# A change to a kernel

A Trainium2 kernel in raw Bass. Each change is traced through the code before it is run; then its result is given, and at the end why.

## The inputs

From the reference program:

~~~python
kernel_name = 'mk_gnn_preln_d4_gnn_r32_34ef06'
~~~

The reference program's inputs, by name, type and shape:

~~~text
x: float32 [3125, 256]
src: int32 [53125]
dst: int32 [53125]
edge_attr_4: float32 [53125, 4]
edge_attr_64: float32 [53125, 64]
L0_gnn_gamma: float32 [256]
L0_gnn_beta: float32 [256]
L0_gnn_W1: float32 [256, 256]
L0_gnn_a_src1: float32 [4, 64]
L0_gnn_a_dst1: float32 [4, 64]
L0_gnn_b1: float32 [256]
L0_gnn_W2: float32 [256, 256]
L0_gnn_a_src2: float32 [8, 32]
L0_gnn_a_dst2: float32 [8, 32]
L0_gnn_b2: float32 [256]
L0_gnn_Wu: float32 [512, 256]
L0_gnn_bu: float32 [256]
L1_gnn_mlp_w: float32 [5, 512, 256]
L1_gnn_mlp_b: float32 [5, 256]
L1_gnn_ew1: float32 [5, 1, 128]
L1_gnn_ew2: float32 [5, 3, 128]
L1_gnn_bn_g: float32 [5, 256]
L1_gnn_bn_b: float32 [5, 256]
L2_gnn_W: float32 [256, 256]
L2_gnn_b: float32 [256]
L3_gnn_W1: float32 [256, 576]
L3_gnn_b1: float32 [256]
L3_gnn_W2: float32 [256, 256]
L3_gnn_b2: float32 [256]
L3_gnn_W_ih: float32 [768, 256]
L3_gnn_b_ih: float32 [768]
L3_gnn_W_hh: float32 [768, 256]
L3_gnn_b_hh: float32 [768]
~~~

## The kernel

This version passes the check below. Parts that the changes do not touch are left out, as marked.

~~~python
from contextlib import ExitStack
import numpy as np
import concourse.bass as bass
from concourse import mybir
F32 = mybir.dt.float32
F16 = mybir.dt.float16
BF16 = mybir.dt.bfloat16
I32 = mybir.dt.int32
U32 = mybir.dt.uint32
ALU = mybir.AluOpType
ACT = mybir.ActivationFunctionType
AX = mybir.AxisListType
ET = mybir.EngineType
P = 128
N = 3125
NT = -(-N // P)
NP = NT * P
D = 256
E = 53125
CH = -(-E // P)
EP = CH * P
GR = 110
NB = 4
S = GR * NB
# ... lines 25 to 28 left out
HW = 16
HD = 512
# ... lines 31 to 33 left out
ZF = 2000
PLAN_CHUNKS = 15
# ... lines 36 to 44 stand in the diff
W = 400
NC = NP // W
assert NC * W == NP and NC % 2 == 0
PT = 5
# ... lines 49 to 51 left out
BLANK = 5
# ... lines 53 to 56 left out
        self.engine, self.semaphore, self.base, self.n = engine, semaphore, 0, 0
    def did(self, instruction):
        instruction.then_inc(self.semaphore, 1)
        self.n += 1
        return self.n
    def need(self, n):
        self.engine.wait_ge(self.semaphore, self.base + n)
    def link(self, instruction):
        self.need(self.did(instruction))
# ... lines 66 to 72 left out
def looped(engine, rounds, work):
    work(0)
    with engine.Fori(1, rounds) as i:
        work(i)
# ... lines 77 to 79 left out
    _, values = nc.values_load_multi_w_load_instructions(
        table[0:1, bass.ds(at, count)], engines=[engine], min_val=0, max_val=top,
        skip_runtime_bounds_check_because="the table is clamped to this range when it is made")
    return values
def program(nc, a, out):
    top = ExitStack()
    with top:
        def sb(name, shape, dt, ctx=top):
            return ctx.enter_context(nc.sbuf_tensor(name, shape, dt))
        def ps(name, shape, dt, ctx):
            return ctx.enter_context(nc.psum_tensor(name, shape, dt))
        def sem(name, over_stages=False):
            handle = nc.alloc_semaphore(name=name)
            (lasting if over_stages else of_stage).append(handle)
            return handle
# ... lines 95 to 100 left out
        def dram(name, shape, dt):
            return nc.dram_tensor(name, shape, dt, kind="Internal").ap()
# ... lines 103 to 110 left out
        ones = sb("ones", [P, P], F32)
        iota_bf = sb("iota_bf", [P, P], BF16)
        ident_bf = sb("ident_bf", [P, P], BF16)
        deg = sb("deg", [P, NT], F32)
# ... lines 115 to 122 stand in the diff
        F_sb = sb("F_sb", [P, NT, 4], F32)
# ... lines 124 to 128 left out
        tab = sb("tab", [P, NT, 2 * HW], F32)
# ... lines 130 to 136 stand in the diff
        attr4_step = sb("attr4_step", [P, S, 4], F32, early)
        self_s = sb("self_s", [P, NT, HW], F32, early)
        step_dram = dram("step_dram", [S], I32)
# ... lines 140 to 146 stand in the diff
        count_dram = dram("count_dram", [KD + P, 1], F32)
        by_src = dram("by_src", [NP, NP], F16)
        with ExitStack() as ctx:
            iota_i = sb("iota_i", [P, P], I32, ctx)
            pidx_i = sb("pidx_i", [P, 1], I32, ctx)
            dst_i = sb("dst_i", [HP, HJ], I32, ctx)
# ... lines 153 to 163 left out
            with nc.Block() as block:
                @block.sync
                def _(sp):
                    sp.dma_start(dst_i[:], a["dst"][0:E].rearrange("(p j) -> p j", p=HP)).then_inc(dst_in, 16)
                    sp.dma_start(x_sb[:], a["x"].rearrange("(t p) d -> p t d", p=P)).then_inc(x_in, 16)
                    sp.wait_ge(zeros_ready, 1)
                    whole = count_dram[0:KD, :].rearrange("(z p f) o -> z p (f o)", z=NZ, p=P)
                    with sp.Fori(0, NZ) as z:
# ... lines 172 to 182 stand in the diff
                def _(dve):
# ... lines 184 to 260 left out
                def _(dve):
                    made.extend(norm_vector(dve, name, source))
                @block.scalar
                def _(act):
                    norm_root(act, *made)
# ... lines 266 to 271 left out
        with ExitStack() as ctx:
# ... lines 273 to 297 left out
            before = sb("before", [GR, NB, P], F32, ctx)
            after = sb("after", [GR, NB, P], F32, ctx)
            last_row = sb("last_row", [GR, NB, P], F32, ctx)
            ends = sb("ends", [1, 2], F32, ctx)
# ... lines 302 to 312 left out
            with nc.Block() as block:
# ... lines 314 to 367 left out
                def _(dve):
# ... lines 369 to 423 left out
                    own = iota_row[0:GR].unsqueeze(1).broadcast_to(flat)
# ... lines 425 to 440 left out
                def _(act):
                    norm_root(act, *norms[0])
                    apply_tiles(x_sb, h0, h0_ready)
                    norm_root(act, *norms[1])
        with ExitStack() as ctx:
# ... lines 446 to 464 left out
            with nc.Block() as block:
                @block.sync
                def _(sp):
                    for k in range(2):
                        sp.dma_start(wall[:, k, 0:256], a["W1"][k * P:(k + 1) * P, :]).then_inc(w_in, 16)
                        sp.dma_start(wall[:, k, 256:512], a["W2"][k * P:(k + 1) * P, :]).then_inc(w_in, 16)
                    for n, (one, two) in enumerate((("a_src1", "a_src2"), ("a_dst1", "a_dst2"))):
                        for c, name in enumerate((one, two)):
                            row = a[name].rearrange("h c -> (h c)")
                            sp.dma_start(arep[:, n, c * 256:(c + 1) * 256], row.partition_broadcast(P)).then_inc(w_in, 16)
                    sp.dma_start(gb[:, :, 0], a["gamma"].rearrange("(k p) -> p k", k=2)).then_inc(w_in, 16)
                    sp.dma_start(gb[:, :, 1], a["beta"].rearrange("(k p) -> p k", k=2)).then_inc(w_in, 16)
                @block.vector
                def _(dve):
                    o = Order(dve, w_order)
                    dve.wait_ge(w_in, 160)
                    for k in range(2):
                        for n in range(2):
# ... lines 483 to 485 left out
                            at = HD + n * HW
# ... lines 487 to 505 left out
                def _(act):
                    act.wait_ge(dvar, 1)
                    nc.scalar.activation(dinv[:], dsmall[:, 1, :], ACT.Sqrt).then_inc(droot, 1)
# ... lines 509 to 526 left out
                def _(act):
                    for t in range(NT):
                        if t >= 2:
                            act.wait_ge(zT_ps, t - 1)
                        nc.scalar.activation(zs[:, t % 2, :], h0[:, t, :], ACT.Identity, bias=shift[:, t:t + 1],
                                             scale=rstd[:, t:t + 1]).then_inc(z_ready, 1)
# ... lines 533 to 571 left out
                def _(sp):
                    for t in range(NT):
                        u = t % 5
                        sp.wait_ge(score_out, t + 1)
                        sp.dma_start(att_dram[t * P:(t + 1) * P, :], orow[:, u, :]).then_inc(row_out[u], 16)
                        sp.dma_start(score_dram[t * P:(t + 1) * P, :], srow[:, u, :]).then_inc(row_out[u], 16)
                    for u in range(5):
                        sp.wait_ge(row_out[u], 32 * R)
# ... lines 580 to 596 left out
        with ExitStack() as ctx:
            top_acc = sb("top_acc", [P, NT, SROW], F32, ctx)
            idx = [sb(f"idx{q}", [P, 4], I32, ctx) for q in range(2)]
# ... lines 600 to 607 left out
            prior = sb("prior", [P, 4], F32, ctx)
# ... lines 609 to 618 left out
            (idx_ready, turned_in, run_ready, run_turned, rhs_ready, tops, added, place_ready, slots_ready, placed, a_order, keys_used,
             places_free, self_in, own_in, loops) = (sem("a_" + x) for x in (
                 "idx_ready", "turned_in", "run_ready", "run_turned", "rhs_ready", "tops", "added", "place_ready", "slots_ready", "placed",
                 "order", "keys_used", "places_free", "self_in", "own_in", "loops"))
            with nc.Block() as block:
# ... lines 624 to 632 stand in the diff
                            sp.wait_ge(keys_used, g + 1)
# ... lines 634 to 643 left out
                def _(act):
                    def indices(g, q):
                        nc.scalar.copy(idx[q][:], src_step[:, bass.ds(g * 4, 4)]).then_inc(idx_ready, 1)
                    def work(j, q, i):
# ... lines 648 to 650 left out
                        nc.scalar.copy(place[q][:], place_all[:, bass.ds(j * 4, 2)]).then_inc(slots_ready, 1)
# ... lines 652 to 660 left out
                def _(pool):
                    def gather(q, u):
                        nc.gpsimd.indirect_dma_start(
                            score_g[q][:, u, :], None, score_dram,
                            bass.IndirectOffsetOnAxis(ap=idx[q][:, u:u + 1].bitcast(U32), axis=0)).then_inc(scores_in[q], 16)
                    def work(j, q, i):
                        ahead = not is_last(j, 2)
                        if ahead:
                            pool.wait_ge(rhs_ready, j + 1)
                            pool.wait_ge(idx_ready, j + 3)
                            pool.nop().then_inc(waits_passed, 1)
                        for n in range(2):
# ... lines 673 to 678 left out
                            pool.nop().then_inc(places_free if n == 0 else waits_passed, 1)
# ... lines 680 to 776 left out
        with ExitStack() as ctx:
            with ExitStack() as inner:
                idx = [sb(f"b_idx{q}", [P, 4], I32, inner) for q in range(2)]
# ... lines 780 to 798 left out
                with nc.Block() as block:
                    @block.sync
                    def _(sp):
                        with sp.Fori(0, G4 // 2) as i:
                            for q in range(2):
                                sp.wait_ge(hotT_ready, i * 2 + q + 1)
                                sp.nop().then_inc(waits_passed, 1)
                                sp.dma_start(dl_rep[q][:], dl_dram[bass.ds((i * 2 + q) * 4, 4), :].partition_broadcast(P)).then_inc(rep_in[q], 16)
                    @block.scalar
                    def _(act):
                        def indices(g, q):
                            nc.scalar.copy(idx[q][:], src_step[:, bass.ds(g * 4, 4)]).then_inc(idx_ready, 1)
                        def slots(g, q):
                            nc.scalar.copy(number[q][:], number_all[:, bass.ds(g * 4 + 2, 2)])
                            nc.scalar.copy(place[q][:], place_all[:, bass.ds(g * 4 + 2, 2)]).then_inc(slots_ready, 1)
# ... lines 814 to 836 left out
                    def _(pool):
                        def gather(q, u):
                            nc.gpsimd.indirect_dma_start(
                                row_g[q][:, u, :], None, att_dram,
                                bass.IndirectOffsetOnAxis(ap=idx[q][:, u:u + 1].bitcast(U32), axis=0)).then_inc(rows_in[q], 16)
                        def work(j, q, i):
                            ahead = not is_last(j, 2)
                            if ahead:
                                pool.wait_ge(idx_ready, j + 3)
                            for n in range(2):
                                if ahead:
                                    for u in (2 * n, 2 * n + 1):
                                        pool.wait_ge(msg_ready, j * 4 + u + 1)
                                        pool.nop().then_inc(waits_passed, 1)
# ... lines 851 to 854 left out
                                pool.nop().then_inc(places_free if n == 0 else waits_passed, 1)
                                nc.gpsimd.indirect_dma_start(
                                    count_dram, bass.IndirectOffsetOnAxis(ap=place[q][:, n:n + 1].bitcast(U32), axis=0),
                                    number[q][:, n:n + 1], None, compute_op=ALU.add).then_inc(placed, 16)
                        for q in range(2):
                            pool.wait_ge(idx_ready, q + 1)
                            for u in range(4):
                                gather(q, u)
                        rounds(pool, work)
                        pool.wait_ge(placed, G4 * 32)
                    @block.tensor
                    def _(pe):
                        def look_up(g, q, tiles):
                            pe.wait_ge(hotT_ready, g + 3)
# ... lines 869 to 884 left out
                        def pair_of(i, last):
                            tiles = read_registers(nc, step_table, i * 8 + 4, 4 if last else 8, ET.PE, NT - 1)
                            work(i * 2, 0, i, tiles[0:4])
                            work(i * 2 + 1, 1, i, tiles[4:8])
# ... lines 889 to 894 left out
                    def _(dve):
# ... lines 896 to 906 left out
                        def weigh(g, q, u):
                            TT(msg[q][:, u, :].rearrange("p (h c) -> p h c", h=HW), row_g[q][:, u, 0:HD].rearrange("p (h c) -> p h c", h=HW),
                               weight[q][:, u, :].unsqueeze(2).broadcast_to([P, HW, HD // HW]), ALU.mult).then_inc(msg_ready, 1)
                        def add_sums(g, q, u, tiles):
                            dve.wait_ge(sums_ready, g * 4 + u + 1)
                            dve.wait_ge(added, g * 4 + u + 1)
                            own = acc[:, bass.ds(tiles[u], 1), 0:HD].rearrange("p o s -> p (o s)")
                            TT(own, own, p_out[u][:], ALU.add).then_inc(added, 1)
                        def add_weights(g, q, u, tiles):
                            own = acc[:, bass.ds(tiles[u], 1), HD:].rearrange("p o s -> p (o s)")
# ... lines 917 to 985 left out
            with ExitStack() as inner:
# ... lines 987 to 992 left out
                cnt = [sb(f"cnt{q}", [P, HALF], F32, inner) for q in range(2)]
# ... lines 994 to 1001 stand in the diff
                own_tile = sb("own_tile", [P, EJ], F32, inner)
                run_place = sb("run_place", [P, EJ], F32, inner)
                place_sum = sb("place_sum", [P, EJ], F32, inner)
# ... lines 1005 to 1010 left out
                tile_i = sb("tile_i", [NT, 1], I32, inner)
                steps_bc = sb("steps_bc", [NT, P], F32, inner)
# ... lines 1013 to 1019 stand in the diff
                halves = [sem(f"c_halves{q}") for q in range(2)]
                p_val = [ps(f"p_val{v}", [P, 4, P], F32, inner) for v in range(2)]
                p_uni = [ps(f"p_uni{v}", [P, D], F32, inner) for v in range(2)]
# ... lines 1023 to 1025 left out
                with nc.Block() as block:
                    @block.gpsimd
                    def _(pool):
                        nc.gpsimd.iota(edge_i[:], pattern=[[1, EJ]], base=0, channel_multiplier=EJ).then_inc(iotas_made, 1)
                        nc.gpsimd.iota(iota_s[:], pattern=[[1, S]], base=0, channel_multiplier=0).then_inc(iotas_made, 1)
# ... lines 1031 to 1037 stand in the diff
                        def load(t, q):
                            rows = count_dram[bass.ds(t * (P * NP), P * NP), :].rearrange("(p f) o -> p (f o)", p=P)
                            sp.dma_start(cnt[q][:], rows[:, q * HALF:(q + 1) * HALF]).then_inc(cnt_in[q], 16)
                        def store(t, q):
                            sp.wait_ge(halves[q], t + 1)
                            sp.nop().then_inc(waits_passed, 1)
# ... lines 1044 to 1055 left out
                    def _(dve):
                        s = Order(dve, s_order)
                        TT, TS = nc.vector.tensor_tensor, nc.vector.tensor_scalar
                        def count_by_tile():
                            s.did(TS(tri_ex[:], iota_row[0:NT, 0:NT], pidx[0:NT, 0:1], None, ALU.is_gt))
                            s.did(TS(tri_in[:], iota_row[0:NT, 0:NT], pidx[0:NT, 0:1], None, ALU.is_ge))
# ... lines 1062 to 1072 stand in the diff
                            s.did(TS(place_sum[:], edge_f[:], float(S * P - E + 1), None, ALU.add))
                            s.link(TS(own_tile[:], edge_f[:], float(E), None, ALU.is_ge))
                            s.link(TT(place_sum[:], place_sum[:], own_tile[:], ALU.mult))
                            for t in range(NT):
                                s.link(TS(own_tile[:], src_tile[:], float(t), None, ALU.is_equal))
# ... lines 1078 to 1080 left out
                        def place_tiles():
                            dve.wait_ge(count_sums, 1)
# ... lines 1083 to 1089 left out
                            dve.wait_ge(count_sums, 2)
                            s.did(nc.vector.scalar_tensor_tensor(offset[:], few[:, 64:64 + NT], float(P), offset[:], ALU.mult, ALU.add))
                            s.link(nc.vector.tensor_copy(tile_n[:, 2:3], few[0:NT, 96:97]))
# ... lines 1093 to 1099 stand in the diff
                            s.link(TT(run_place[:], run_place[:], own_tile[:], ALU.mult))
                            s.link(TT(place_sum[:], place_sum[:], run_place[:], ALU.add))
# ... lines 1102 to 1109 left out
                        with dve.Fori(0, R) as i:
# ... lines 1111 to 1123 left out
                            for u in range(5):
                                t = i * 5 + u
                                dve.wait_ge(uni_ready, t + 1)
                                own = x_sb[:, bass.ds(t, 1), :].rearrange("p o d -> p (o d)")
                                TT(own, own, p_uni[u % 2][:], ALU.add).then_inc(x_added, 1)
# ... lines 1129 to 1138 left out
                    def _(act):
# ... lines 1140 to 1143 left out
                        def round_of(i):
# ... lines 1145 to 1148 left out
                            for u in range(5):
                                act.wait_ge(val_turned, 5 + i * 5 + u + 1)
                                nc.scalar.copy(valT[:, u], p_val[u % 2][:]).then_inc(valT_ready, 1)
# ... lines 1152 to 1154 left out
                    def _(pe):
                        pe.wait_ge(counts_ready, 1)
                        nc.tensor.matmul(few[:, 0:NT], upper[:], per_part[:], start=True, stop=True)
                        nc.tensor.matmul(few[0:NT, 32:33], per_part[:], ones[:, 0:1], start=True, stop=True).then_inc(count_sums, 1)
                        pe.wait_ge(steps_ready, 1)
# ... lines 1160 to 1166 stand in the diff
                                t = i * 5 + u
# ... lines 1168 to 1183 left out
        with ExitStack() as ctx:
            hT = sb("hT", [P, 2, NP], F32, ctx)
# ... lines 1186 to 1188 left out
            wslot = sb("wslot", [P, 4, D], F32, ctx)
# ... lines 1190 to 1197 stand in the diff
            bn_raw = sb("bn_raw", [P, 2, NC, 6], F32, ctx)
            bn_mv = sb("bn_mv", [P, 2, 2], F32, ctx)
            bn_rs = sb("bn_rs", [P, 4, 2], F32, ctx)
            dinv_dram = dram("dinv_dram", [NP], F32)
            p_hi = [ps(f"p_hi{m}", [P, W], F32, ctx) for m in range(2)]
# ... lines 1203 to 1207 left out
            s_turned, s_taken, s_in, s_applied = sem("s_turned"), sem("s_taken"), sem("s_in"), sem("s_applied")
            with nc.Block() as block:
                @block.scalar
                def _(act):
                    apply_tiles(x_sb, h1, s_applied)
                @block.sync
                def _(sp):
                    sp.dma_start(dinv_dram.rearrange("(t p) -> p t", p=P), dinv[:]).then_inc(s_in, 16)
                    sp.wait_ge(s_in, 16)
                    sp.dma_start(dinv_rep[:], dinv_dram.partition_broadcast(P)).then_inc(s_in, 16)
                    for n, name in enumerate(("mlp_b", "bn_g", "bn_b")):
                        for m in range(2):
                            sp.dma_start(bn_tab[:, :, n, m], a[name].rearrange("l (m p) -> m p l", m=2)[m]).then_inc(s_in, 16)
                    sp.wait_ge(s_in, 16 * 8)
# ... lines 1222 to 1244 left out
            (turned, rest_ready, high_ready, low_ready, sums, low_out, agg_ready, news, new_ready, chunk_used, scales_ready,
# ... lines 1246 to 1252 stand in the diff
            def load_chunk(sp, l, i, q):
                sp.wait_ge(chunk_used, l * NC + i * 2 + q + 1)
                sp.nop().then_inc(waits_passed, 1)
# ... lines 1256 to 1271 left out
            def sum_up(dve, l, c):
                for m in range(2):
                    dve.wait_ge(low_out, l * (2 * NC) + c * 2 + m + 1)
                    part = aggT[:, m, bass.ds(c * W, W)]
                    nc.vector.tensor_tensor(part, p_hi[m][:], low_sb[m][:], ALU.add).then_inc(halfway, 1)
                    dve.wait_ge(halfway, l * (2 * NC) + c * 2 + m + 1)
                    nc.vector.tensor_tensor(part, part, dinv_rep[:, bass.ds(c * W, W)], ALU.mult).then_inc(agg_ready, 1)
            with nc.Block() as block:
                @block.sync
                def _(sp):
                    with sp.Fori(0, LAYERS) as l:
# ... lines 1283 to 1285 left out
                        sp.nop().then_inc(waits_passed, 1)
# ... lines 1287 to 1289 left out
                        with sp.Fori(1, NC // 2) as i:
                            for q in range(2):
                                load_chunk(sp, l, i, q)
# ... lines 1293 to 1330 stand in the diff
                    def layer_product(l, c):
# ... lines 1332 to 1368 left out
                def _(act):
                    act.nop().then_inc(new_ready, 2)
                    def take_new(l, c):
                        act.wait_ge(news, l * (2 * NC) + c * 2 + 2)
                        act.nop().then_inc(waits_passed, 1)
# ... lines 1374 to 1376 left out
                    def norm_piece(piece):
                        own = slice(piece * PT * P, (piece + 1) * PT * P)
# ... lines 1379 to 1452 left out
                def _(pe):
                    for t in range(NT):
                        if t >= 2:
                            pe.wait_ge(s_taken, 2 * NT + t - 1)
                        for m in range(2):
                            k = nc.tensor.transpose(p_turn[t % 2][:, m, :], hT[:, m, t * P:(t + 1) * P], ident[:])
                        k.then_inc(s_turned, 1)
                @block.vector
                def _(dve):
                    for t in range(NT):
                        dve.wait_ge(s_turned, 2 * NT + t + 1)
                        nc.vector.tensor_tensor(x_sb[:, t, :].rearrange("p (m d) -> p m d", m=2), x_sb[:, t, :].rearrange("p (m d) -> p m d", m=2),
                                                p_turn[t % 2][:], ALU.add).then_inc(s_taken, 1)
        end_stage()
        with ExitStack() as ctx:
# ... lines 1468 to 1473 left out
            rows = [sb(f"g_rows{q}", [P, NP], F16, ctx) for q in range(2)]
# ... lines 1475 to 1492 left out
                def _(sp):
                    sp.dma_start(gw[:], a["L2_W"].rearrange("(k p) d -> p k d", k=2)).then_inc(g_in, 16)
                    sp.dma_start(g_brow[:], a["L2_b"].partition_broadcast(P)).then_inc(g_in, 16)
# ... lines 1496 to 1516 left out
                def _(act):
                    apply_tiles(x_sb, hx, applied)
                    for t in range(NT + 1):
                        if t < NT:
                            act.wait_ge(hw_ready, t + 1)
                            nc.scalar.copy(hw_parts[:, t, 0, :], hx[:, t, :]).then_inc(high_ready, 1)
                        if t > 0:
                            act.wait_ge(rest_ready, t)
                            nc.scalar.mul(hw_parts[:, t - 1, 1, :], rest[(t - 1) % 2][:], LO).then_inc(low_ready, 1)
# ... lines 1526 to 1550 left out
            with nc.Block() as block:
# ... lines 1552 to 1556 left out
                def _(sp):
                    def load(t, q, i):
                        sp.wait_ge(blocks, t * 5 + 5)
                        sp.nop().then_inc(waits_passed, 1)
                        sp.dma_start(rows[q][:], by_src[bass.ds(t * P, P), :]).then_inc(rows_in[q], 16)
                    source_tiles(sp, load)
                    load(NT - 1, 0, 0)
# ... lines 1564 to 1593 left out
                def _(act):
                    def low_sums(t, q, i):
                        act.wait_ge(conv_ready, t + 1)
                        act.wait_ge(x_added, t + 1)
                        nc.scalar.mul(low_sb[q][:], p_conv[q][:, 1, :], 1.0 / LO).then_inc(low_out, 1)
                    source_tiles(act, low_sums)
                    low_sums(NT - 1, 0, 0)
                @block.vector
                def _(dve):
# ... lines 1603 to 1610 left out
                    def finish(t, q):
                        dve.wait_ge(low_out, t + 1)
                        o.link(nc.vector.tensor_tensor(sum_sb[q][:], p_conv[q][:, 0, :], low_sb[q][:], ALU.add))
                        own = x_sb[:, bass.ds(t, 1), :].rearrange("p o d -> p (o d)")
# ... lines 1615 to 1625 left out
        with ExitStack() as ctx:
# ... lines 1627 to 1632 left out
            with ExitStack() as inner:
                row_part = sb("row_part", [P, NT, D], F32, inner)
                attr_w = sb("attr_w", [P, 2, D], F32, inner)
                with ExitStack() as inmost:
# ... lines 1637 to 1643 left out
                    with nc.Block() as block:
# ... lines 1645 to 1657 left out
                        def _(pool):
                            nc.gpsimd.memset(attr_w[:], 0.0).then_inc(w_zero, 1)
                            nc.gpsimd.memset(agg_sum[:], 0.0).then_inc(w_zero, 1)
# ... lines 1661 to 1684 left out
                        def _(act):
                            apply_tiles(x_sb, h3, applied)
                            for t in range(NT):
                                act.wait_ge(products, t + 1)
                                nc.scalar.copy(col_part[:, t, :], p_parts[t % 2][1][:]).then_inc(col_ready, 1)
                        @block.vector
                        def _(dve):
# ... lines 1692 to 1696 left out
                            for t in range(NT):
                                if t + 1 < NT:
                                    take(t + 1)
# ... lines 1700 to 1706 stand in the diff
                turn_hot = [sb(f"turn_hot{q}", [P, 4, P], BF16, inner) for q in range(2)]
# ... lines 1708 to 1710 left out
                local = [sb(f"m_local{q}", [P, 4], F32, inner) for q in range(2)]
# ... lines 1712 to 1715 left out
                (idx_ready, turn_hot_ready, sum_hot_ready, hotT_ps, attrT_ps, turned_sb, pre_done, pre_added, msg_ready, sums_ready,
                 added, local_ready) = (sem("e_" + x) for x in (
# ... lines 1718 to 1720 left out
                ends_in = [sem(f"e_ends_in{q}") for q in range(2)]
                attrs_in = [sem(f"e_attrs_in{q}") for q in range(2)]
                with nc.Block() as block:
                    @block.sync
                    def _(sp):
                        def load(g, q, i):
                            sp.wait_ge(idx_ready, g + 1)
                            sp.wait_ge(local_ready, g + 1)
# ... lines 1729 to 1736 stand in the diff
                        looped(sp, G4 // 2, pair_of)
                    @block.gpsimd
                    def _(pool):
                        def gather(g, q):
                            pool.wait_ge(idx_ready, g + 3)
                            pool.wait_ge(pre_added, g + 1)
                            pool.nop().then_inc(waits_passed, 1)
                            for u in range(4):
                                nc.gpsimd.indirect_dma_start(
                                    col_rows[q][:, u, :], None, col_dram,
                                    bass.IndirectOffsetOnAxis(ap=idx[q][:, u:u + 1].bitcast(U32), axis=0)).then_inc(rows_in[q], 16)
                        def pair_of(i):
                            gather(i * 2, 0)
                            gather(i * 2 + 1, 1)
                        looped(pool, G4 // 2, pair_of)
                    @block.tensor
                    def _(pe):
                        pe.nop().then_inc(attrT_ps, 2)
                        def turn(g, q, i):
                            pe.wait_ge(attrs_in[q], i * 16 + 16)
# ... lines 1757 to 1783 left out
                        def pair_of(i):
                            tiles = read_registers(nc, by_src_table, i * 8 + 4, 8, ET.PE, NT - 1)
                            products(i * 2 + 1, 1, i, tiles[0:4])
                            turn(i * 2 + 2, 0, i + 1)
                            add_up(i * 2, 0)
                            products(i * 2 + 2, 0, i + 1, tiles[4:8])
                            turn(i * 2 + 3, 1, i + 1)
                            add_up(i * 2 + 1, 1)
# ... lines 1792 to 1799 left out
                    def _(act):
                        act.nop().then_inc(idx_ready, 2)
                        def prepare(g, q, i):
# ... lines 1803 to 1809 stand in the diff
                            nc.scalar.copy(attrT[q][:], p_attrT[:])
                            act.wait_ge(hotT_ps, g + 1)
                            nc.scalar.copy(hotT[q][:], p_hotT[:]).then_inc(turned_sb, 1)
# ... lines 1813 to 1815 left out
                        def pair_of(i):
                            finish(i * 2, 0)
                            prepare(i * 2 + 2, 0, i + 1)
                            finish(i * 2 + 1, 1)
                            prepare(i * 2 + 3, 1, i + 1)
# ... lines 1821 to 1826 left out
                    def _(dve):
# ... lines 1828 to 1830 left out
                        dve.nop().then_inc(local_ready, 2)
                        def choose(g, q, i):
# ... lines 1833 to 1839 stand in the diff
                            for u in range(4):
                                r = TS(turn_hot[q][:, u, :], iota_bf[:], local[q][:, u:u + 1], None, ALU.is_equal)
                            r.then_inc(turn_hot_ready, 1)
                        def choose_again(q, u):
                            return TS(sum_hot[q][:, u, :], iota_row[:], local[q][:, u:u + 1], None, ALU.is_equal)
# ... lines 1845 to 1852 left out
                        def add_sums(g, q, tiles, ahead):
                            for u in range(4):
# ... lines 1855 to 1857 left out
                                own = agg_sum[:, bass.ds(tiles[u], 1), :].rearrange("p o d -> p (o d)")
                                TT(own, own, p_sum[u // 2][:, u % 2, :], ALU.add).then_inc(added, 1)
# ... lines 1860 to 1867 left out
                        def pair_of(i):
                            tiles = read_registers(nc, by_src_table, i * 8, 8, ET.DVE, NT - 1)
                            work(i * 2, 0, i, tiles[0:4])
                            work(i * 2 + 1, 1, i, tiles[4:8])
# ... lines 1872 to 1882 left out
                        dve.wait_ge(added, S + 4)
# ... lines 1884 to 1912 left out
            with nc.Block() as block:
                @block.sync
                def _(sp):
                    sp.dma_start(w2[:], a["m_W2T"].rearrange("(k p) d -> p k d", k=2)).then_inc(u_in, 16)
                    sp.dma_start(wi[:], a["m_W_ihT"].rearrange("(k p) d -> p k d", k=2)).then_inc(u_in, 16)
                    sp.dma_start(wh[:], a["m_W_hhT"].rearrange("(k p) d -> p k d", k=2)).then_inc(u_in, 16)
                    for name, row in (("m_b2", b2), ("m_b_ih", bi), ("m_b_hh", bh)):
                        sp.dma_start(row[:], a[name].partition_broadcast(P)).then_inc(u_in, 16)
# ... lines 1921 to 2000 left out
                def _(dve):
# ... lines 2002 to 2012 left out
                    def work(t, q, i):
# ... lines 2014 to 2027 left out
                        own = x_sb[:, bass.ds(t, 1), :].rearrange("p o d -> p (o d)")
# ... lines 2029 to 2031 left out
                        TT(own, own, cand[q][:, D:], ALU.add).then_inc(rows_ready, 1)
# ... lines 2033 to 2047 left out
def kernel(**inputs):
    import concourse.bacc as bacc
    from concourse.bass_utils import run_bass_kernel_spmd
    given = {name: np.asarray(value) for name, value in inputs.items()}
    def padded(array, rows, fill=0):
        whole = np.full((rows,) + array.shape[1:], fill, array.dtype)
        whole[:array.shape[0]] = array
        return whole
    arrays = {
        "x": padded(given["x"], NP),
# ... lines 2058 to 2064 stand in the diff
    nc = bacc.Bacc("TRN2", target_bir_lowering=False, num_devices=1)
    a = {name: nc.dram_tensor("in_" + name, array.shape, mybir.dt.from_np(array.dtype), kind="ExternalInput").ap()
# ... lines 2067 to 2071 left out
~~~

## The check

Each version is built for the chip and then run in the instruction-level simulator with its race detector on. The run must end, and the outputs must be finite and agree with the reference within bounds. A version can fail by a data race, a semaphore race, a deadlock, NaN or inf, wrong values, a read of memory that it has not written, or a refusal by the build. The simulator fills memory that was never written with NaN and refuses most reads of bytes that still belong to an earlier tile.

## Change 1, to the kernel above

~~~diff
--- before.py
+++ after.py
@@ -36,9 +36,9 @@
 ED = 64
 PADDST = 4095
 EJ = EP // P
-REC = ED + 4
-AT_DST, AT_LOCAL = ED, ED + 1
+ENDS = 2
 RJ = 16
+REC = ED + ENDS
 BIG = 1.0e30
 EPS = 1e-5
 LAYERS = 5
@@ -115,8 +115,7 @@
         dinv = sb("dinv", [P, NT], F32)
         step_table = sb("step_table", [1, S], I32)
         by_src_table = sb("by_src_table", [1, S], I32)
-        edge_dst = sb("edge_dst", [P, EJ], F32)
-        edge_local = sb("edge_local", [P, EJ], F32)
+        by_src_first = sb("by_src_first", [P, S], F32)
         edge_place = sb("edge_place", [P, EJ], I32)
         src_step = sb("src_step", [P, S], I32)
         dl_step = sb("dl_step", [P, S], F32)
@@ -130,7 +129,8 @@
         early = top.enter_context(ExitStack())
         zeros = sb("zeros", [P, ZF], F32, early)
         waits_passed = sem("waits_passed", True)
-        blank = sb("blank", [P, BLANK, REC], F32, early)
+        blank = sb("blank", [P, BLANK, REC], I32, early)
+        blank_ready = sem("blank_ready")
         blank_out = sem("blank_out", True)
         key_step = sb("key_step", [P, S], F32, early)
         last_step = sb("last_step", [P, S], F32, early)
@@ -140,7 +140,7 @@
         pen_dram = dram("pen_dram", [S * P], F32)
         key_dram = dram("key_dram", [S * P], F32)
         dl_dram = dram("dl_dram", [S, P], F32)
-        rec_dram = dram("rec_dram", [S * P + P, REC], F32)
+        rec_dram = dram("rec_dram", [S * P + P, REC], I32)
         seg_dram = dram("seg_dram", [S * P + 2], F32)
         att_dram = dram("att_dram", [NP, ROW], F32)
         score_dram = dram("score_dram", [NP, SROW], F32)
@@ -172,11 +172,17 @@
                         sp.dma_start(whole[bass.ds(z, 1)].rearrange("z p f -> (z p) f"), zeros[:]).then_inc(zeros_out, 16)
                     sp.dma_start(count_dram[KD:KD + P, :], zeros[:, 0:1]).then_inc(zeros_out, 16)
                     sp.wait_ge(x_in, 16)
+                @block.scalar
+                def _(act):
+                    act.wait_ge(blank_ready, 2)
+                    act.dma_start(rec_dram[0:S * P, :].rearrange("(p n r) c -> p n (r c)", p=P, r=BLANK),
+                                  blank[:].rearrange("p r c -> p (r c)").unsqueeze(1).broadcast_to([P, S // BLANK, BLANK * REC])
+                                  ).then_inc(blank_out, 16)
                 @block.gpsimd
                 def _(pool):
                     nc.gpsimd.memset(zeros[:], 0.0).then_inc(zeros_ready, 1)
-                    nc.gpsimd.memset(blank[:, :, 0:AT_LOCAL], 0.0)
-                    nc.gpsimd.memset(blank[:, :, AT_LOCAL:], -1.0)
+                    nc.gpsimd.memset(blank[:, :, 0:ED + 1], 0).then_inc(blank_ready, 1)
+                    nc.gpsimd.memset(blank[:, :, ED + 1:], -1).then_inc(blank_ready, 1)
                     nc.gpsimd.iota(iota_i[:], pattern=[[1, P]], base=0, channel_multiplier=0).then_inc(iota_made, 1)
                     nc.gpsimd.iota(pidx_i[:], pattern=[[0, 1]], base=0, channel_multiplier=1).then_inc(iota_made, 1)
                 @block.vector
@@ -624,9 +630,6 @@
                 @block.sync
                 def _(sp):
                     sp.dma_start(self_s[:], score_dram.rearrange("(t p) s -> p t s", p=P)[:, :, 0:HW]).then_inc(self_in, 16)
-                    sp.dma_start(rec_dram[0:S * P, :].rearrange("(p n r) c -> p n (r c)", p=P, r=BLANK),
-                                 blank[:].rearrange("p r c -> p (r c)").unsqueeze(1).broadcast_to([P, S // BLANK, BLANK * REC])
-                                 ).then_inc(blank_out, 16)
                     def load_pair(i):
                         for q in range(2):
                             g = i * 2 + q
@@ -994,8 +997,6 @@
                 half = [sb(f"half{q}", [P, HALF], F16, inner) for q in range(2)]
                 deg_half = sb("deg_half", [P, 2, NT], F32, inner)
                 src_all = sb("src_all", [P, EJ], I32, inner)
-                dst_all = sb("dst_all", [P, EJ], I32, inner)
-                part_i = sb("part_i", [P, EJ], I32, inner)
                 edge_i = sb("edge_i", [P, EJ], I32, inner)
                 edge_f = sb("edge_f", [P, EJ], F32, inner)
                 src_tile = sb("src_tile", [P, EJ], F32, inner)
@@ -1013,7 +1014,7 @@
                 iota_s = sb("iota_s", [NT, S], I32, inner)
                 passed = sb("passed", [NT, S], F32, inner)
                 few = ps("c_few", [P, 512], F32, inner)
-                few_row = ps("c_few_row", [1, 512], F32, inner)
+                first_all = ps("c_first_all", [P, 512], F32, inner)
                 s_order, edges_in, iotas_made, count_sums, counts_ready, steps_ready = (sem("c_" + x) for x in (
                     "s_order", "edges_in", "iotas_made", "count_sums", "counts_ready", "steps_ready"))
                 cnt_in, stored = [[sem(f"c_{x}{q}") for q in range(2)] for x in ("cnt_in", "stored")]
@@ -1031,7 +1032,6 @@
                     @block.sync
                     def _(sp):
                         sp.dma_start(src_all[:], a["src"].rearrange("(p j) -> p j", p=P)).then_inc(edges_in, 16)
-                        sp.dma_start(dst_all[:], a["dst"].rearrange("(p j) -> p j", p=P)).then_inc(edges_in, 16)
                         sp.dma_start(wu[:], a["Wu"].rearrange("(k p) d -> p k d", k=4)).then_inc(c_in, 16)
                         for name, w in (("b1", slice(0, 256)), ("b2", slice(256, HD)), ("bu", slice(HD, HD + D))):
                             sp.dma_start(brow[:, w], a[name].partition_broadcast(P)).then_inc(c_in, 16)
@@ -1062,11 +1062,8 @@
                             s.did(TS(upper[:], iota_row[:], pidx[:, 0:1], None, ALU.is_gt))
                             dve.wait_ge(iotas_made, 2)
                             s.did(nc.vector.tensor_copy(edge_f[:], edge_i[:]))
-                            dve.wait_ge(edges_in, 32)
-                            s.did(nc.vector.tensor_copy(edge_dst[:], dst_all[:]))
-                            s.did(TS(part_i[:], src_all[:], P - 1, None, ALU.bitwise_and))
+                            dve.wait_ge(edges_in, 16)
                             s.link(TS(src_all[:], src_all[:], 7, None, ALU.logical_shift_right))
-                            s.did(nc.vector.tensor_copy(edge_local[:], part_i[:]))
                             s.did(nc.vector.tensor_copy(src_tile[:], src_all[:]))
                             s.link(TS(own_tile[:], edge_f[:], float(E), float(P), ALU.is_ge, ALU.mult))
                             s.link(TT(src_tile[:], src_tile[:], own_tile[:], ALU.add))
@@ -1093,7 +1090,8 @@
                             s.link(TS(passed[:], iota_s[:], tile_n[:, 2:3], None, ALU.is_ge))
                             dve.nop().then_inc(steps_ready, 1)
                             dve.wait_ge(count_sums, 3)
-                            s.link(TS(by_src_table[:], few_row[:, 0:S], float(NT - 1), None, ALU.min))
+                            s.did(TS(by_src_first[:], first_all[:, 0:S], float(P), None, ALU.mult))
+                            s.link(TS(by_src_table[:], first_all[0:1, 0:S], float(NT - 1), None, ALU.min))
                         def place_edges(t):
                             s.link(TS(own_tile[:], src_tile[:], column(iota_row, t), None, ALU.is_equal))
                             s.link(nc.vector.tensor_tensor_scan(run_place[:], own_tile[:], own_tile[:], column(offset, t), ALU.add, ALU.max))
@@ -1160,7 +1158,7 @@
                         nc.tensor.matmul(few[:, 64:64 + NT], steps_bc[:], tri_ex[:], start=True, stop=True)
                         nc.tensor.matmul(few[0:NT, 96:97], tri_in[:], tile_n[:, 1:2], start=True, stop=True).then_inc(count_sums, 1)
                         pe.wait_ge(steps_ready, 2)
-                        nc.tensor.matmul(few_row[:, 0:S], ones[0:NT, 0:1], passed[:], start=True, stop=True).then_inc(count_sums, 1)
+                        nc.tensor.matmul(first_all[:, 0:S], ones[0:NT, :], passed[:], start=True, stop=True).then_inc(count_sums, 1)
                         pe.nop().then_inc(val_turned, 5)
                         def round_of(i):
                             for u in range(5):
@@ -1190,8 +1188,7 @@
             ewslot = sb("ewslot", [4, D], F32, ctx)
             FT = sb("FT", [4, NP], F32, ctx)
             dinv_rep = sb("dinv_rep", [P, NP], F32, ctx)
-            records = [sb(f"records{q}", [P, RJ, REC], F32, ctx) for q in range(2)]
-            record_place = [sb(f"record_place{q}", [P, RJ], I32, ctx) for q in range(2)]
+            records = [sb(f"records{q}", [P, RJ, REC], I32, ctx) for q in range(2)]
             low_sb = [sb(f"low_sb{m}", [P, W], F32, ctx) for m in range(2)]
             rest = [sb(f"rest{v}", [P, 2, P], F32, ctx) for v in range(2)]
             bn_tab = sb("bn_tab", [P, LAYERS, 3, 2], F32, ctx)
@@ -1246,7 +1243,7 @@
              var_ready, root_ready, bn_order, scaled, w_loaded, w_used) = (sem("l_" + x) for x in (
                  "turned", "rest_ready", "high_ready", "low_ready", "sums", "low_out", "agg_ready", "news", "new_ready", "chunk_used",
                  "scales_ready", "var_ready", "root_ready", "bn_order", "scaled", "w_loaded", "w_used"))
-            halfway, halfway2, meta_made = sem("l_halfway"), sem("l_halfway2"), sem("l_meta_made")
+            halfway, halfway2 = sem("l_halfway"), sem("l_halfway2")
             records_in = [sem(f"l_records_in{q}") for q in range(2)]
             records_out = [sem(f"l_records_out{q}") for q in range(2)]
             chunk_in = [sem(f"l_chunk_in{q}") for q in range(2)]
@@ -1293,38 +1290,24 @@
                 @block.gpsimd
                 def _(pool):
                     pool.wait_ge(blank_out, 16)
-                    attrs = a["attr64"].rearrange("(p j) c -> p j c", p=P)
-                    def load(b, q, i):
-                        pool.dma_start(records[q][:, :, 0:ED], attrs[:, bass.ds(b * RJ, RJ), :]).then_inc(records_in[q], 16)
-                    def send(b, q, i):
-                        own = bass.ds(b * RJ, RJ)
-                        nc.gpsimd.tensor_copy(records[q][:, :, AT_DST:AT_DST + 1], edge_dst[:, own].unsqueeze(2)).then_inc(meta_made, 1)
-                        nc.gpsimd.tensor_copy(records[q][:, :, AT_LOCAL:AT_LOCAL + 1], edge_local[:, own].unsqueeze(2)).then_inc(meta_made, 1)
-                        nc.gpsimd.tensor_copy(record_place[q][:], edge_place[:, own]).then_inc(meta_made, 1)
-                        pool.wait_ge(meta_made, b * 3 + 5)
-                        pool.wait_ge(records_in[q], i * 16 + 16)
-                        pool.nop().then_inc(waits_passed, 1)
+                    edges = a["edges"].rearrange("(p j) c -> p j c", p=P)
+                    def load(b):
+                        pool.dma_start(records[b % 2][:], edges[:, b * RJ:(b + 1) * RJ, :]).then_inc(records_in[b % 2], 16)
+                    load(0)
+                    for b in range(EJ // RJ):
+                        q = b % 2
+                        if b >= 1:
+                            pool.wait_ge(records_out[1 - q], (b + 1) // 2 * (16 * RJ))
+                        if b + 1 < EJ // RJ:
+                            load(b + 1)
+                        pool.wait_ge(records_in[q], b // 2 * 16 + 16)
                         for j in range(RJ):
+                            at = b * RJ + j
                             nc.gpsimd.indirect_dma_start(
-                                rec_dram, bass.IndirectOffsetOnAxis(ap=record_place[q][:, j:j + 1].bitcast(U32), axis=0),
+                                rec_dram, bass.IndirectOffsetOnAxis(ap=edge_place[:, at:at + 1].bitcast(U32), axis=0),
                                 records[q][:, j, :], None).then_inc(records_out[q], 16)
-                    def pair_of(i):
-                        for q in range(2):
-                            send(i * 2 + q, q, i)
-                            pool.wait_ge(records_out[1 - q], (i + q) * (16 * RJ))
-                            pool.nop().then_inc(waits_passed, 1)
-                            load(i * 2 + q + 1, 1 - q, i + q)
-                    BLOCKS = EJ // RJ
                     for q in range(2):
-                        nc.gpsimd.memset(records[q][:, :, AT_LOCAL + 1:], 0.0).then_inc(meta_made, 1)
-                    load(0, 0, 0)
-                    looped(pool, BLOCKS // 2 - 1, pair_of)
-                    send(BLOCKS - 2, 0, BLOCKS // 2 - 1)
-                    pool.wait_ge(records_out[1], (BLOCKS // 2 - 1) * (16 * RJ))
-                    load(BLOCKS - 1, 1, BLOCKS // 2 - 1)
-                    send(BLOCKS - 1, 1, BLOCKS // 2 - 1)
-                    for q in range(2):
-                        pool.wait_ge(records_out[q], BLOCKS // 2 * (16 * RJ))
+                        pool.wait_ge(records_out[q], EJ // RJ // 2 * (16 * RJ))
                 @block.tensor
                 def _(pe):
                     pe.nop().then_inc(chunk_used, 2)
@@ -1700,7 +1683,7 @@
                                 dve.wait_ge(products, t + 1)
                                 nc.vector.tensor_tensor(row_part[:, t, :], p_parts[t % 2][0][:], m_brow[:], ALU.add).then_inc(row_ready, 1)
                 attrs = [sb(f"m_attrs{q}", [P, 4, ED], F32, inner) for q in range(2)]
-                ends = [sb(f"m_ends{q}", [P, 4, REC - ED], F32, inner) for q in range(2)]
+                ends = [sb(f"m_ends{q}", [P, 4, ENDS], I32, inner) for q in range(2)]
                 idx = [sb(f"m_idx{q}", [P, 4], I32, inner) for q in range(2)]
                 col_rows = [sb(f"col_rows{q}", [P, 4, D], F32, inner) for q in range(2)]
                 msg = [sb(f"m_msg{q}", [P, 4, D], F32, inner) for q in range(2)]
@@ -1729,8 +1712,8 @@
                             sp.wait_ge(attrT_ps, g + 1)
                             sp.nop().then_inc(waits_passed, 1)
                             rows = rec_dram[bass.ds(g * (4 * P), 4 * P), :].rearrange("(u p) c -> p u c", p=P)
-                            sp.dma_start(ends[q][:], rows[:, :, ED:]).then_inc(ends_in[q], 16)
-                            sp.dma_start(attrs[q][:], rows[:, :, 0:ED]).then_inc(attrs_in[q], 16)
+                            sp.dma_start(ends[q][:], rows[:, :, ED:ED + ENDS]).then_inc(ends_in[q], 16)
+                            sp.dma_start(attrs[q][:], rows[:, :, 0:ED].bitcast(F32)).then_inc(attrs_in[q], 16)
                         def pair_of(i):
                             load(i * 2, 0, i)
                             load(i * 2 + 1, 1, i)
@@ -1803,7 +1786,7 @@
                             act.wait_ge(ends_in[q], 16 if i is None else i * 16 + 16)
                             if i is not None:
                                 act.wait_ge(rows_in[q], i * 64)
-                            nc.scalar.copy(idx[q][:], ends[q][:, :, AT_DST - ED:AT_DST - ED + 1].rearrange("p u o -> p (u o)")).then_inc(idx_ready, 1)
+                            nc.scalar.copy(idx[q][:], ends[q][:, :, 0:1].rearrange("p u o -> p (u o)")).then_inc(idx_ready, 1)
                             act.wait_ge(attrT_ps, g + 3)
                             if i is not None:
                                 act.wait_ge(pre_done, g - 1)
@@ -1833,7 +1816,7 @@
                             dve.wait_ge(ends_in[q], 16 if i is None else i * 16 + 16)
                             if i is not None:
                                 dve.wait_ge(sum_hot_ready, g - 1)
-                            nc.vector.tensor_copy(local[q][:], ends[q][:, :, AT_LOCAL - ED:AT_LOCAL - ED + 1].rearrange("p u o -> p (u o)")).then_inc(local_ready, 1)
+                            TT(local[q][:], ends[q][:, :, 1:2].rearrange("p u o -> p (u o)"), by_src_first[:, bass.ds(g * 4, 4)], ALU.subtract).then_inc(local_ready, 1)
                             dve.wait_ge(local_ready, g + 3)
                             if i is not None:
                                 dve.wait_ge(hotT_ps, g - 1)
@@ -2058,7 +2041,8 @@
         "src": padded(given["src"], EP),
         "dst": padded(given["dst"], EP, PADDST),
         "attr4": padded(given["edge_attr_4"], EP),
-        "attr64": padded(given["edge_attr_64"], EP),
+        "edges": np.concatenate([padded(given["edge_attr_64"], EP).view(np.int32), padded(given["dst"], EP)[:, None],
+                                 padded(given["src"], EP)[:, None]], axis=1),
     }
     arrays.update({short: np.ascontiguousarray(given[name]) for short, name in NAMES.items()})
     arrays.update({short: np.ascontiguousarray(given[name].T) for short, name in TURNED.items()})
~~~

### Trace

1. Hunks in order.
 - Constants: ENDS = 2, REC = 66 (was 68), AT_* gone.
 - Top tensors: edge_dst and edge_local out, by_src_first [P, 440] F32 in.
 - blank becomes I32; blank_ready is new; rec_dram becomes I32 [56448, 66].
 - First block: a scalar function issues the blank DMA; the pool memsets take new ranges and increments.
 - Attention stage: the old blank DMA goes.
 - Counting stage: dst_all and part_i out, few_row becomes first_all [P, 512], edges_in wait 32 becomes 16, conversions removed, one multiply added, matmul widened to 128 rows.
 - Layer stage: records I32, record_place and meta_made out, the pool loop unrolled.
 - Message stage: ends I32 [P, 4, 2], bitcast on attrs, idx from column 0, local by subtraction.
 - Host: "edges" replaces "attr64".

2. Blank DMA. Pool runs `memset(blank[:, :, 0:ED + 1], 0)` and `memset(blank[:, :, ED + 1:], -1)`, each incrementing blank_ready. The ranges 0..64 and 65..65 cover all 66 columns. Scalar waits for 2, which needs both, so its read is ordered after both writes. Shapes: 56320 rows = 128 * 88 * 5; the destination is [128, 88, 330], the source [128, 330] broadcast to [128, 88, 330]. Descriptors: 128 * 88 = 11264 runs of 1320 bytes, 704 per engine, far below the 65,535 limit that the Trainium skill gives for DMAs from SP or ACT. No dtype changes, so the hardware queue is legal. Pool waits on no one before the memsets, so no cycle forms.

3. Lifetime of blank. It is in `early`, as before, and blank_out is a lasting semaphore. The DMA now begins one or more stages sooner. Where early closes, and whether a wait stands before that, is left out; earlier issue shortens any exposure. blank_ready is a stage semaphore, waited once by scalar in the first block. Whether another scalar function stands in that block is also left out.

4. Does anything write rec_dram before the blanks have landed? Pool's `wait_ge(blank_out, 16)` stands before all scatters. The single increment is 16, so the full count means all data landed.

5. Counting stage waits. edges_in was incremented by the src and dst loads; only src remains, giving 16, and the wait is 16. Then `s.link(TS(src_all[:], src_all[:], 7, ...))` shifts in place. The removed part_i was the only printed reader of the unshifted value. The src_tile copy follows the link's wait. own_tile reads edge_f, whose did precedes that link, so it is complete. src_tile is then added to after own_tile's link, whose count includes the copy. No printed reader of the removed tensors survives.

6. The matmul: lhsT ones[0:25, :] is [25, 128], rhs passed [25, 440], output [128, 440] fp32, 1760 bytes of a 2 KiB bank. start and stop are both true. few_row already reserved 512 fp32 in the partitions, so PSUM use stays equal. steps_ready 2 follows the passed link. The output in every partition is the number of tiles ended by step s, an exact small integer.

7. `s.did(TS(by_src_first[:], first_all[:, 0:S], 128.0, mult))` waits on count_sums 3. The next TS reads the same PSUM on the same engine and writes a different tensor, so no hazard lies between them, and its link covers both increments. Each has one PSUM input. The table takes partition 0, with NT - 1 as ceiling; by_src_first has no ceiling. Does that matter for steps past the last used one? There it is 25 * 128 = 3200, the records are blank with src -1, and local = -3201, matching no iota value. For real steps the tile is at most 24 and both agree.

8. Pool loop, EJ // RJ = 26 blocks. b = 0: load(0) earlier, load(1), wait records_in[0] >= 16, 16 scatters giving records_out[0] = 256. b = 1: wait records_out[0] >= 256, load(2) into slot 0, wait records_in[1] >= 16. b = 2: wait records_out[1] >= 3 // 2 * 256 = 256, load(3), wait records_in[0] >= 32. b = 12: wait records_out[1] >= 6 * 256; blocks 1, 3, ..., 11 are six. b = 25: wait records_out[0] >= 13 * 256, no load, wait records_in[1] >= 12 * 16 + 16 = 208 from 13 loads. The end waits are 3328 each, 13 blocks * 256.

9. Can another increment meet one of these waits early? load(b + 2) on a slot follows in program order the records_in wait of block b, so at most one load per semaphore is in flight. Scatters of block b + 2 start only after block b's total was waited at b + 1. Each wait needs the sum of everything issued on its semaphore. Unambiguous.

10. Dropped nops on waits_passed: each stood after a wait as its own instruction. Here the waits stand directly before DMAs, as in the printed row-out stage (`sp.wait_ge(score_out, t + 1)` then dma_start). At b = 25 two waits precede a scatter, and the Trainium skill does not say how many waits one instruction carries. The scalar copy after ends_in and rows_in has two waits as well, though it is not a DMA.

11. Scatter operands: offset edge_place[:, at:at+1] I32 bitcast to U32, at up to 415 of 416. edge_place was filled in the counting stage, by other blocks, and is not rewritten here. Rows are [128, 66] of I32. The Trainium skill requires unique indices within one scatter. Padding edges use S * P - E + 1 + e, masked to e >= E, so they take distinct rows within the final 128 (offset 1 to 123 before any shift in unseen lines). The values of edge_place are not altered by the diff. RAW on records is closed by records_in.

12. Host array: attr64 padded and viewed as int32 is [53248, 64]; with dst and src it is 66 wide. dst and src must be int32 already, since sync DMAs put them in I32 tensors without a cast. The float bits travel through copies only. Padding dst is now 0 rather than 4095, but those rows lie past S * P and are never read by load.

13. Message loads: `rows[:, :, ED:ED + ENDS]` is [128, 4, 2] into ends; `rows[:, :, 0:ED].bitcast(F32)` is same-width into F32 attrs, no cast DMA. The last g is 109, rows 55808..56319, inside. ends reuse is guarded by idx_ready and local_ready at g + 1, both readers still incrementing once.

14. idx: scalar copies I32 to I32, values at most 3124, exact through fp32. Blank gives index 0, which is a valid row.

15. local: TT(I32 ends column 1, F32 by_src_first[:, ds(g * 4, 4)], subtract) into F32. Are the inputs legal? Both are SBUF, all 128 partitions, starting in one quadrant; each stream is converted to fp32. Operand shapes are [P, 4]. Step s = g * 4 + u matches record row (u p). Values stay under 2^24. Example: src 300 in a tile-2 step gives 300 - 256 = 44, as the old masked value. Blank: -1 - 128 * tile is negative. TT is used beside TS in the same function by add_sums. For g = 109 the slice is 436..439. The following wait local_ready g + 3 counts the two from the nop plus g + 1.

16. Space: the top gives back 3328 bytes and takes 1760; records and blank shrink; dst_all, part_i and record_place go. No pressure arises.

17. Weighing. No fault was reached. The riskiest new access is the DVE read of by_src_first with an unclamped tile; the `-1` memset of column 65 closes it for unused steps. For the unrolled scatters, `wait_ge(records_out[1 - q], (b + 1) // 2 * (16 * RJ))` closes slot reuse. What remains open is unseen: early's closing point and the first block's other functions. The forecast is a pass.

Verdict before the run: it passes the check (chance of passing: 86 in 100).

### Result

The version failed with a data race.

~~~text
RaceCondition: Single-core race (core 0)
WRITE(hT) without proper synchronization with prior op READ(blank) that updates blank_out to 16, but this WRITE only waited on blank_out >= 0. The prior op is SDMA packets on HWDGE queue of Activation (qActDynamicHW) engines 0,1,2,3,4,5,6,7,8,9,10,11,12,13,14,15 (#0 on engine 0).
Prior Instruction I-72 : ACT DMACopy wait:S[blank_ready]>=2 out=[dt.int32@rec_dram_set:[[330, 11264], [1, 1], [1, 330]]] in=[dt.int32@blank_set:[[330, 128], [0, 88], [1, 330]]] queue=qActDynamicHW mode=Copy oob_is_err=True cce_op=AluOpType.bypass single_packet=False ant_dge_precooked=False  update:S[blank_out]+=16
Current Instruction I-5240 : DVE TensorCopy wait:S[s_turned]>=16 out=[dt.float32@hT_set+1920:[[6400, 128], [3200, 2], [1, 128]]] in=[dt.float32@l_p_turn1_set:[[256, 128], [1, 256]]]  update:S[s_taken]++1
~~~

## Trying a fix

The DVE copy into hT, I-5240, reuses bytes of blank while the ACT DMA I-72 may still read them: the copy carries no order after blank_out 16. The change moved the blank DMA from sync's queue in the attention stage to ACT's in the first block. The only printed wait for blank_out is pool's in the layer stage, which does not hold DVE back there. The old DMA was likely covered by later sync DMAs: in one ring a later packet's write follows an earlier packet's read, and those later DMAs were waited for. No printed DMA follows it on ACT's queue. A repair must put an engine's wait for 16 in a block that ends before `early` closes. The attention block, where sync reads blank in the passing version, is such a place; a wait in the first block would hold that stage back.

~~~diff
--- before.py
+++ after.py
@@ -630,4 +630,5 @@
                 @block.sync
                 def _(sp):
+                    sp.wait_ge(blank_out, 16)
                     sp.dma_start(self_s[:], score_dram.rearrange("(t p) s -> p t s", p=P)[:, :, 0:HW]).then_inc(self_in, 16)
                     def load_pair(i):
~~~

With the full 16 counted, all reads of blank have ended before sync leaves the attention block, and the block's end orders the other engines after sync, so the write of hT is covered. The DMA was issued in an earlier block and waits only on pool's two memsets, so no cycle forms. No space is added. The remaining risk is a second fault in the layer or message stage, such as the unrolled scatters, that this race hid. Chance of passing: 85 in 100.

The patched version passed the check.

The pass confirms that a wait for 16 in the attention block orders every later reuse of `blank`; the patched version was not run on a chip. The patch cures the fault and keeps the early issue on ACT. It gives up the overlap of the blank DMA with the attention block's `self_s` load and the sync work behind it. The same wait at the end of sync's function there would also precede the block's end. The try's "must" is too strict: what has to come after the read is the first write over the bytes, so a wait in any block that ends before that write serves as well. That later sync DMAs covered the old copy stays a guess, marked likely.

## Why change 1 failed

The message names the fault: a write over freed bytes must be ordered after the read of the DMA that reads them, and this write waited for nothing that follows that read. A wait for the DMA's full 16 gives the order.

Pool's late wait also stood in the passing kernel, so it was not what protected these bytes. There the copy ran on sync's queue, ahead of `load_pair` in the attention stage, whose DMA lines are left out. The Trainium skill's page "DMA: Bandwidth & Descriptors" says that within one queue of one SDMA engine, when a later descriptor completes, an earlier one has finished reading. That a later sync transfer gave this order is likely, since part of the code is left out. A layout difference is not excluded.

On a chip an overwrite during the read would put wrong words into `rec_dram`. Nothing printed orders the end of the read before that write, but long stages lie between; whether the DMA could still be running is not run.

The trace in hindsight. Step 3 went wrong: "earlier issue shortens any exposure". It treated more elapsed time as order and closed without a semaphore. Step 4 asked only whether `rec_dram` was complete before the scatters, not whether the source `blank` was still being read. Step 2 noticed the hardware queue and checked `blank_ready`, shapes, descriptor counts, dtype and cycles, but not what orders the end of the read. Step 17 listed the closing point of `early` as open, yet named the `by_src_first` read as the riskiest access and forecast a pass.

The printed code showed three things before the run. `blank` is in `early`, a stack of its own inside `top` that can be closed before the end. The removed lines were an `sp.dma_start` followed by `load_pair`, whose name suggests more sync loads, while the new one is an `act.dma_start` with none printed behind it. The one printed `blank_out` wait is in the layer stage, after `hT = sb("hT", [P, 2, NP], F32, ctx)` and an earlier block. The closing of `early` and the addresses are not printed, so the overlap could be suspected but not proved. The patched version passed with the unrolled loop and the counts of steps 8 and 9 unchanged.

To carry over. When a DMA moves to another issuing queue, find what orders the end of its read before the reuse of its source buffer, for example a wait for its own full count, or a wait for later DMAs that follow it in every ring it uses. Order lent by later DMAs of the old queue does not move with it, and issuing earlier is not an order.
